# A change to a kernel

A Trainium2 kernel in raw Bass. Each change is traced through the code before it is run; then its result is given, and at the end why.

## The inputs

The reference program's inputs, by name, type and shape:

~~~text
L0_attn_a_x: float32 [4, 512, 128]
L0_attn_a_in_proj_w: float32 [256, 128]
L0_attn_a_conv_w: float32 [128, 8]
L0_attn_a_conv_b: float32 [128]
L0_attn_a_x_proj_w: float32 [40, 128]
L0_attn_a_dt_proj_w: float32 [128, 8]
L0_attn_a_dt_proj_b: float32 [128]
L0_attn_a_A_log: float32 [128, 16]
L0_attn_a_D_param: float32 [128]
L0_attn_a_out_proj_w: float32 [128, 128]
L0_attn_a_ln1_g: float32 [128]
L0_attn_a_ln1_b: float32 [128]
L0_attn_a_ln2_g: float32 [128]
L0_attn_a_ln2_b: float32 [128]
L0_attn_a_w1: float32 [512, 128]
L0_attn_a_b1: float32 [512]
L0_attn_a_w2: float32 [128, 512]
L0_attn_a_b2: float32 [128]
L0_attn_b_ln1_g: float32 [128]
L0_attn_b_ln1_b: float32 [128]
L0_attn_b_Wqkv: float32 [128, 384]
L0_attn_b_bqkv: float32 [384]
L0_attn_b_Wo: float32 [128, 128]
L0_attn_b_bo: float32 [128]
L0_attn_b_ln2_g: float32 [128]
L0_attn_b_ln2_b: float32 [128]
L0_attn_b_W1: float32 [128, 512]
L0_attn_b_b1: float32 [512]
L0_attn_b_W2: float32 [512, 128]
L0_attn_b_b2: float32 [128]
L0_ffn_gate_w: float32 [128, 24]
L0_ffn_gate_b: float32 [24]
L0_ffn_w1: float32 [24, 128, 512]
L0_ffn_b1: float32 [24, 512]
L0_ffn_w2: float32 [24, 512, 128]
L0_ffn_b2: float32 [24, 128]
~~~

## The kernel

This version passes the check below. Parts that the changes do not touch are left out, as marked.

~~~python
from contextlib import ExitStack
import numpy as np
import concourse.bass as bass
from concourse import mybir
P = 128
D = 128
NB = 4
T = 512
TT = T // P
NT = NB * TT
NS = 16
NCONV = 8
RANK = 8
FF = 512
FB = FF // P
NE = 24
# ... lines 17 to 19 left out
NH = 16
# ... lines 21 to 23 left out
AHEAD = 8
SKIP_AT, GATES_AT = 8, 28
ROW = D + 1
# ... lines 27 to 32 left out
LEAD = 4
# ... lines 34 to 44 left out
        self.bank = ctx.enter_context(nc.psum_tensor("bank", [P, 8, T], F32))
        self.X = self.sb("X", [P, NT, D])
        self.rows0 = self.sb("rows0", [P, NT, ROW])
        self.XN = self.rows0[:, :, 0:D]
        self.UN = self.sb("UN", [P, NT, D])
        self.ident = self.sb("ident", [P, P])
# ... lines 51 to 72 left out
    def tiles(self, k):
        return self.bank[:, k, :].rearrange("p (t n) -> p t n", n=P)
class Stage:
    def __init__(self, core, tag):
        self.core, self.tag, self.ctx = core, tag, ExitStack()
        self.leading, self.sems = [], []
# ... lines 79 to 105 left out
    def __init__(self, st, tag):
        self.st, self.tag = st, tag
# ... lines 108 to 114 left out
    def __init__(self, st, name, of=None):
        self.again = of is not None
        self.stats = of.stats if of else st.sb(name + "_stats", [P, NT, 6])
        self.mv = of.mv if of else st.sb(name + "_mv", [P, NT, 2])
        self.ve = st.sb(name + "_ve", [P, NT])
        self.rs = st.sb(name + "_rs", [P, NT])
        self.negmean = st.sb(name + "_negmean", [P, NT])
        self.shift = st.sb(name + "_shift", [P, NT])
        self.stats_done = of.stats_done if of else st.sem(name + "_stats_done")
        self.mean_var_ready = of.mean_var_ready if of else st.sem(name + "_mean_var_ready")
        self.var_eps_ready = st.sem(name + "_var_eps_ready")
        self.rstd_ready = st.sem(name + "_rstd_ready")
        self.shift_ready = st.sem(name + "_shift_ready")
        self.normed = st.sem(name + "_normed")
def apart(eng, core):
    eng.sem_inc(core.apart, 1)
def norm_stats(v, ln, src, b):
    tiles = range(b * TT, b * TT + TT)
    for i in tiles:
        v.bn_stats(ln.stats[:, i, :], src[:, i, :]).then_inc(ln.stats_done, 1)
    v.wait_ge(ln.stats_done, b * TT + TT)
    for i in tiles:
        v.bn_aggr(ln.mv[:, i, :], ln.stats[:, i, :]).then_inc(ln.mean_var_ready, 1)
def norm_apply(v, ln, src, dst, b):
    v.wait_ge(ln.mean_var_ready, b * TT + TT)
    v.wait_ge(ln.rstd_ready, b + 1)
    for i in range(b * TT, b * TT + TT):
        v.tensor_scalar(dst[:, i, :], src[:, i, :], ln.mv[:, i, 0:1], ln.rs[:, i:i + 1],
                        ALU.subtract, ALU.mult).then_inc(ln.normed, 1)
def norm_scalar(act, ln, src, dst, b):
    act.wait_ge(ln.shift_ready, b + 1)
    for i in range(b * TT, b * TT + TT):
        act.activation(dst[:, i, :], src[:, i, :], ACT.Identity, bias=ln.shift[:, i:i + 1],
                       scale=ln.rs[:, i:i + 1]).then_inc(ln.normed, 1)
def norm_pool(g, core, ln, b):
    c = slice(b * TT, b * TT + TT)
    g.wait_ge(ln.mean_var_ready, b * TT + TT)
    if ln.again:
        g.tensor_scalar(ln.ve[:, c], ln.mv[:, c, 1], 1.0 + EPS, EPS * EPS, ALU.mult, ALU.add).then_inc(ln.var_eps_ready, 1)
    else:
        g.tensor_scalar(ln.ve[:, c], ln.mv[:, c, 1], EPS, None, ALU.add).then_inc(ln.var_eps_ready, 1)
    g.tensor_scalar(ln.negmean[:, c], ln.mv[:, c, 0], -1.0, None, ALU.mult).then_inc(ln.var_eps_ready, 1)
    g.wait_ge(ln.var_eps_ready, 2 * b + 2)
    g.tensor_tensor(ln.rs[:, c], ln.ve[:, c], core.half[:, c], ALU.pow).then_inc(ln.rstd_ready, 1)
    g.wait_ge(ln.rstd_ready, b + 1)
    g.tensor_tensor(ln.shift[:, c], ln.negmean[:, c], ln.rs[:, c], ALU.mult).then_inc(ln.shift_ready, 1)
def row(x, i):
    return x[:, bass.ds(i, 1), :].rearrange("p a n -> p (a n)")
def combine(v, core, added, b, layer):
    tiles = range(b * TT, b * TT + TT)
    v.wait_ge(core.back_in[b], 16 * TOPK * layer)
    for k in range(TOPK):
        if k:
            v.wait_ge(added[0], b * TT + TT)
        for i in tiles:
# ... lines 170 to 177 stand in the diff
        self.gate_w, self.gate_b = sb("gate_w", [P, NE]), sb("gate_b", [P, NE])
        self.b1all = sb("b1all", [P, NE, FB])
# ... lines 180 to 260 left out
    def sync(self, sp):
        e, core = self, self.core
# ... lines 263 to 279 left out
        if e.layer == 2:
            for b in range(NB):
                sp.wait_ge(e.added[1], b * TT + TT)
# ... lines 283 to 291 stand in the diff
        if k == 0:
# ... lines 293 to 299 stand in the diff
        e, core = self, self.core
        for j in range(SLOT_TILES):
# ... lines 302 to 305 left out
    def copy(self, act, b):
        e = self
        act.wait_ge(e.turned, LEAD + b + 1)
        act.wait_ge(e.score_ready, LEAD + b - 1)
        act.activation(e.xT[:, b % 2, :], e.core.bank[:, e.T_BANK, :], ACT.Identity).then_inc(e.xT_ready, 1)
        act.activation(e.rows1[:, b * TT:b * TT + TT, 0:D], e.core.XN[:, b * TT:b * TT + TT, :],
                       ACT.Identity).then_inc(e.rows1_ready, 1)
    def scalar(self, act):
        e, core = self, self.core
# ... lines 315 to 342 left out
    def choose(self, v, b):
        e, c, p = self, slice(b * TT, b * TT + TT), b % 2
        v.wait_ge(e.score_ready, LEAD + b + 1)
        v.tensor_tensor(e.score[:, c, :], e.core.bank[:, e.R_BANK, 0:TT * NE].rearrange("p (t e) -> p t e", e=NE),
                        e.gate_b[:].unsqueeze(1).to_broadcast([P, TT, NE]), ALU.add).then_inc(e.score_biased, 1)
        v.wait_ge(e.score_biased, LEAD + b + 1)
        for i in range(b * TT, b * TT + TT):
            v.max(e.best[:, i, :], e.score[:, i, :]).then_inc(e.best_ready, 1)
        v.wait_ge(e.best_ready, b * TT + TT)
        for i in range(b * TT, b * TT + TT):
            v.max_index(e.best_at[:, i, :], e.best[:, i, :], e.score[:, i, :]).then_inc(e.best_at_ready, 1)
        v.wait_ge(e.best_at_ready, b * TT + TT)
        e.then(v, v.tensor_copy(e.expert[:, c, :], e.best_at[:, c, 0:TOPK]))
        e.then(v, v.tensor_tensor(e.chosen[:, p].rearrange("p t k e -> p (t k) e"),
                                  e.iota_e[:].unsqueeze(1).to_broadcast([P, TT * TOPK, NE]),
                                  e.expert[:, c, :].rearrange("p t k -> p (t k)").unsqueeze(2)
                                  .to_broadcast([P, TT * TOPK, NE]), ALU.is_equal))
        v.wait_ge(e.rank_ready, LEAD + b - 1)
        v.tensor_tensor(e.memberb[:, p], e.chosen[:, p, :, 0, :], e.chosen[:, p, :, 1, :], ALU.add).then_inc(e.member_ready, 1)
        v.wait_ge(e.member_ready, LEAD + b + 1)
        e.then(v, v.tensor_reduce(e.joined[:, p, :], e.memberb[:, p].rearrange("p t e -> p e t"), AX_X, ALU.add))
        if b == 0:
            v.wait_ge(e.carry_set, 1)
        v.tensor_tensor(e.carry[:, b + 1, :], e.carry[:, b, :], e.joined[:, p, :], ALU.add).then_inc(e.carry_ready, 1)
    def locate(self, v, b):
        e, c, p = self, slice(b * TT, b * TT + TT), b % 2
        v.wait_ge(e.rank_ready, LEAD + b + 1)
        v.tensor_tensor(e.place[:, p], e.core.bank[:, e.R_BANK, 2 * P:2 * P + TT * NE].rearrange("p (t e) -> p t e", e=NE),
                        e.base_e[:].unsqueeze(1).to_broadcast([P, TT, NE]), ALU.add).then_inc(e.place_ready, 1)
        v.wait_ge(e.place_ready, LEAD + b + 1)
        e.then(v, v.tensor_tensor(e.placed[:, p], e.chosen[:, p],
                                  e.place[:, p].unsqueeze(2).to_broadcast([P, TT, TOPK, NE]), ALU.mult))
        e.then(v, v.tensor_reduce(e.slotf[:, c, :], e.placed[:, p], AX_X, ALU.add))
        v.tensor_copy(e.slot[:, c, :], e.slotf[:, c, :]).then_inc(e.slot_ready, 1)
    def vector(self, v):
        e, core, X, XF = self, self.core, self.core.X, self.core.XN
        bank, layer = core.bank, e.layer
# ... lines 380 to 416 left out
        for j in range(SLOT_TILES + 3):
# ... lines 418 to 433 left out
            if j == GATES_AT:
                v.wait_ge(e.gexp_ready, 1)
                v.tensor_scalar(e.gsum[:], e.gexp[:], 1.0, None, ALU.add).then_inc(e.gate_step, 1)
                v.wait_ge(e.gate_step, 1)
                v.reciprocal(core.gate[:, 0, :], e.gsum[:]).then_inc(e.gate_step, 1)
            if j == GATES_AT + 1:
                v.wait_ge(e.gate_step, 2)
                v.tensor_tensor(core.gate[:, 1, :], e.gexp[:], core.gate[:, 0, :], ALU.mult).then_inc(e.gate_step, 1)
            if 0 <= j - SKIP_AT < NT:
                v.tensor_tensor(X[:, j - SKIP_AT, :], X[:, j - SKIP_AT, :], XF[:, j - SKIP_AT, :], ALU.add)\
                    .then_inc(e.skip_added, 1)
        v.wait_ge(e.gate_step, 3)
        v.wait_ge(e.skip_added, NT)
# ... lines 447 to 453 stand in the diff
            pe.wait_ge(e.gate_in, 32)
            pe.wait_ge(e.tables_in, 16 * TABLES)
        pe.wait_ge(e.ln_in.normed, b * TT + TT)
        pe.wait_ge(e.xT_ready, LEAD + b)
        for t in range(TT):
            tr = pe.transpose(core.tiles(e.T_BANK)[:, t, :], core.XN[:, b * TT + t, :], core.ident[:])
        tr.then_inc(e.turned, 1)
    def grade(self, pe, b):
        e, core = self, self.core
        pe.wait_ge(e.xT_ready, LEAD + b + 1)
        pe.wait_ge(e.place_ready, LEAD + b)
        for t in range(TT):
            mm = pe.matmul(core.bank[:, e.R_BANK, t * NE:t * NE + NE], e.xT[:, b % 2, t * P:t * P + P], e.gate_w[:],
                           start=True, stop=True)
        mm.then_inc(e.score_ready, 1)
    def rank(self, pe, b):
        e, p, r = self, b % 2, 2 * P
        flat = lambda x: x.rearrange("p t e -> p (t e)")
        out = e.core.bank[:, e.R_BANK, r:r + TT * NE]
        pe.wait_ge(e.member_ready, LEAD + b + 1)
        pe.matmul(out, e.below[:], flat(e.memberb[:, p]), start=True, stop=False, skip_group_check=True)
        for t in range(1, TT):
            pe.matmul(out[:, t * NE:], e.onesb[:], flat(e.memberb[:, p, 0:TT - t, :]), start=False, stop=False,
                      skip_group_check=True)
        if b == 0:
            pe.wait_ge(e.carry_set, 1)
        else:
            pe.wait_ge(e.carry_ready, LEAD + b)
        pe.matmul(out.rearrange("p (t e) -> p t e", e=NE), e.onesb[:], e.carry[:, b, :].unsqueeze(1).to_broadcast([P, TT, NE]),
                  start=False, stop=True, skip_group_check=True).then_inc(e.rank_ready, 1)
    def tensor(self, pe):
        e, core = self, self.core
        bank = core.bank
# ... lines 487 to 520 left out
def mamba(core, st):
    nc, io, bank, X = core.nc, core.io, core.bank, core.X
    win = st.sb("win", [P, 2 * D])
    convw = st.sb("convw", [P, NCONV])
    vec = st.sb("vec", [P, 7])
    LN1G, LN1B, CONVB, DTB, DSKIP, LN2G, LN2B = range(7)
# ... lines 527 to 530 left out
    w1 = st.sb("w1", [P, FF])
# ... lines 532 to 534 left out
    tabs = st.sb("tabs", [P, NE * D])
# ... lines 536 to 540 left out
    nothing = st.sb("nothing", [P, ZERO_ROWS * ROW])
# ... lines 542 to 545 left out
    XC = st.sb("XC", [P, NB, T])
    sz_rows1, bc_xT, dx_tiles = st.sb("sz_rows1", [P, NT * ROW]), st.sb("bc_xT", [P, 2 * T]), st.sb("dx_tiles", [P, AHEAD * ROW + 2 * FB * P])
    xpad = [x[:, 0:NCONV - 1 + T] for x in (spare, dx_tiles)]
    SZ, DX = batches(sz_rows1[:, 0:NB * T]), batches(dx_tiles[:, 0:NB * T])
    DELTA = st.sb("DELTA", [P, NB, T])
# ... lines 551 to 553 left out
    UN, UT = token_major(work[:, 0:NB, :]), work[:, NB:2 * NB, :]
# ... lines 555 to 562 left out
    YZ = DX
    hT = [work[:, FB * p:FB * p + FB, :] for p in range(2)]
    XA, UN2, UT2 = token_major(DELTA[:]), token_major(DX[:]), XC
    plain = XC[:].rearrange("p b n -> p (b n)")
    room = dict(scratch=spare, w1b=spare, rows1=sz_rows1[:], xT=bc_xT[:], b2all=tabs[:], xs=dx_tiles[:, 0:AHEAD * ROW],
                hid=dx_tiles[:, AHEAD * ROW:], ysb=plain[:, 0:4 * D], xsT=plain[:, 4 * D:6 * D])
# ... lines 569 to 571 left out
    a_exp, a_ready = st.sem("a_exp"), st.sem("a_ready")
    taps_ready, pick_ready = st.sem("taps_ready"), st.sem("pick_ready")
    ln_x, ln_2, ln_next = (Norm(st, n) for n in ("ln_x", "ln_2", "ln_next"))
    ln_1 = Norm(st, "ln_1", of=ln_x)
    TURN = (0, 1, 7, 3)
# ... lines 577 to 588 left out
    yz_ready, proj_ready, xa_ready, xa_added = map(st.sem, ("yz_ready", "proj_ready", "xa_ready", "xa_added"))
    xa_turned, xaT_ready, h1_ready, h1_relu = map(st.lead, ("xa_turned", "xaT_ready", "h1_ready", "h1_relu"))
    ffn_ready, x_done, b2_added = st.lead("ffn_ready"), st.lead("x_done"), st.sem("b2_added")
    e = Experts(core, st, 1, ln_next, room)
    with nc.Block() as block:
# ... lines 594 to 636 left out
        def _(g):
# ... lines 638 to 646 left out
            for k in range(NB * NS):
                if on_pool(k + 2):
                    g.wait_ge(b_copied, pool_drives(k + 3))
                    g.tensor_tensor(dbx[3], dbx[3], DX[:, (k + 2) // NS, :],
                                    ALU.mult).then_inc(pool_dbx_ready, 1)
# ... lines 652 to 654 left out
                g.tensor_tensor(hc[:, k % 4, :], h[:, k % 2, :], c_sb[:, k % 2, :], ALU.mult).then_inc(hc_ready, 1)
            for b in range(NB):
# ... lines 657 to 673 stand in the diff
            for b in range(2, NB):
                for k in range(TOPK):
                    e.send(g, b, k)
            e.gpsimd(g)
        @block.scalar
        def _(act):
# ... lines 680 to 682 left out
            def turned(b):
                act.wait_ge(un_turned, b + 1)
                act.activation(UT[:, b, :], bank[:, TURN[b], :], ACT.Identity, bias=vec[:, LN1B:LN1B + 1],
                               scale=vec[:, LN1G:LN1G + 1]).then_inc(uT_ready, 1)
# ... lines 687 to 728 left out
            for k in range(NB * NS):
                b, n = k // NS, k % NS
                act.wait_ge(h_ready, LEAD + k - 1)
                act.activation(decay[:, k % 2, :], DELTA[:, b, :], ACT.Exp, scale=a_neg[:, n:n + 1]).then_inc(decay_ready, 1)
                if on_pool(k + 2):
                    act.wait_ge(b_ready, LEAD + k + 3)
                    act.activation(dbx[3], bank[:, 4 + k % 2, :], ACT.Identity).then_inc(b_copied, 1)
                act.wait_ge(c_ready, LEAD + k + 1)
                act.wait_ge(hc_ready, LEAD + k - 1)
                act.activation(c_sb[:, k % 2, :], bank[:, 6 + k % 2, :], ACT.Identity).then_inc(c_copied, 1)
            def turned_xa(b):
                act.wait_ge(xa_turned, LEAD + b + 1)
# ... lines 741 to 764 stand in the diff
            def measure(b):
                v.wait_ge(x_in[b], 16)
                norm_stats(v, ln_x, X, b)
            measure(0)
            measure(1)
            norm_apply(v, ln_1, X, UN, 0)
            v.wait_ge(core.consts_in, 16)
            v.wait_ge(vec_in, 32)
            for j in range(PE_TAPS):
                v.tensor_scalar(taps[:, j, :], core.ident[:], convw[:, j:j + 1], None, ALU.mult).then_inc(taps_ready, 1)
            v.tensor_scalar(dskip[:], core.ident[:], vec[:, DSKIP:DSKIP + 1], None, ALU.mult).then_inc(taps_ready, 1)
# ... lines 776 to 837 left out
            def scan(k):
# ... lines 839 to 844 left out
                v.tensor_tensor_scan(h[:, k % 2, :], decay[:, k % 2, :], dbx[k % 4],
                                     0.0, ALU.mult, ALU.add).then_inc(h_ready, 1)
            def gate(b):
                v.wait_ge(hc_summed, LEAD + NS * b + NS)
                v.tensor_tensor(YZ[:, b, :], bank[:, b % 2, :], SZ[:, b, :], ALU.mult).then_inc(yz_ready, 1)
# ... lines 850 to 855 left out
                    gate(k // NS - 1)
# ... lines 857 to 882 stand in the diff
        @block.tensor
        def _(pe):
            pe.wait_ge(core.consts_in, 16)
            def turn(b):
                pe.wait_ge(ln_1.normed, b * TT + TT)
                for t in range(TT):
                    tr = pe.transpose(core.tiles(TURN[b])[:, t, :], UN[:, b * TT + t, :], core.ident[:])
                tr.then_inc(un_turned, 1)
            def project(b):
                pe.wait_ge(uT_ready, b + 1)
                pe.wait_ge(xpad_ready, LEAD + b)
                pe.matmul(bank[:, 4, :], win[:, 0:D], UT[:, b, :], start=True, stop=True).then_inc(xin_ready, 1)
                pe.wait_ge(sz_ready, LEAD + b)
                pe.matmul(bank[:, 5, :], win[:, D:2 * D], UT[:, b, :], start=True, stop=True).then_inc(z_ready, 1)
            def convolve(b):
                pe.wait_ge(xpad_ready, LEAD + b + 1)
                pe.wait_ge(late_done, LEAD + b - 1)
                for j in range(PE_TAPS):
                    mm = pe.matmul(bank[:, b % 2, :], taps[:, j, :], xpad[b % 2][:, j:j + T],
# ... lines 902 to 968 left out
            for b in range(NB):
                pe.wait_ge(yz_ready, b + 1)
                for t in range(TT):
                    mm = pe.matmul(core.tiles(4 + b)[:, t, :], YZ[:, b, t * P:t * P + P], wout[:], start=True, stop=True)
                mm.then_inc(proj_ready, 1)
            def turn_xa(b):
                pe.wait_ge(ln_2.normed, b * TT + TT)
                for t in range(TT):
                    tr = pe.transpose(core.tiles(b)[:, t, :], UN2[:, b * TT + t, :], core.ident[:])
                tr.then_inc(xa_turned, 1)
            def hidden(b):
                pe.wait_ge(xaT_ready, LEAD + b + 1)
                for f in range(FB):
                    if b == 0:
                        pe.wait_ge(xa_ready, f + 1)
# ... lines 984 to 1014 stand in the diff
                e.rank(pe, b)
            e.tensor(pe)
def attention(core, st):
    nc, io, bank, X = core.nc, core.io, core.bank, core.X
    UNITS = NB * NH // 4
# ... lines 1020 to 1026 left out
    vec = st.sb("vec", [P, 6])
    LN1G, LN1B, LN2G, LN2B, BQ, BK = range(6)
# ... lines 1029 to 1033 left out
    wo = st.sb("wo", [P, D])
    bo, b2 = st.sb("bo", [P, D]), st.sb("b2", [P, D])
    w1, b1 = st.sb("w1", [P, FF]), st.sb("b1", [P, FB])
    w2 = st.sb("w2", [P, FB, D])
    hide = st.sb("hide", [P, 2, 2, P], BF16)
    XB = core.XN
    v_tiles = st.sb("v_tiles", [P, AHEAD * ROW + 2 * FB * P])
    V = v_tiles[:, 0:NT * D].rearrange("p (t d) -> p t d", d=D)
    A = st.sb("A", [P, NT, D])
    turned = st.sb("turned", [P, 2, T])
    uT = [turned[:, p, :] for p in range(2)]
    front = st.sb("front", [P, 5 * T])
    qk = front[:, 3 * T:].rearrange("p (x n) -> p x n", n=T)
    tabs = st.sb("tabs", [P, NE * D])
    hT = [core.work[:, NB * p:NB * p + NB, :] for p in range(2)]
    ropes = A[:].rearrange("p (b t) d -> p b (t d)", t=TT)
    side, turnedqk = ([x[:, 2 * i:2 * i + 2, :] for x in (ropes, hT[1])] for i in range(2))
    va = [tabs[:, (4 + p) * T:(5 + p) * T].rearrange("p (t h c) -> p t h c", h=4, c=32) for p in range(2)]
    peak = [st.sb(f"peak{p}", [P, TT, 2, 2]) for p in range(2)]
    shift = [st.sb(f"shift{p}", [P, TT, 2, 64], BF16) for p in range(2)]
    low = [turned[:, 1, p * T // 2:(p + 1) * T // 2].bitcast(BF16) for p in range(2)]
    low_turned = bank[:, 6, 0:T // 2].bitcast(BF16)
    spread = st.sb("spread", [P, 4, P], BF16)
    UN = core.UN
    un_halves = UN[:].rearrange("p t d -> p (t d)").rearrange("p (k a n) -> p k a n", k=2, a=2)
    prob = [un_halves[:, 0], un_halves[:, 1], hT[1][:, 0:2, :], hT[1][:, 2:4, :], turn_odd[:]]
# ... lines 1060 to 1066 stand in the diff
    QS, KS = ([spaces[q // 2][:, 4 * (q % 2) + 2 * x:4 * (q % 2) + 2 * x + 2, :] for q in range(4)] for x in range(2))
    parts = [front[:, 0:3 * T].bitcast(BF16).rearrange("p (i n) -> p i n", n=T), hT[0][:].rearrange("p f n -> p (f n)").bitcast(BF16)
             .rearrange("p (i n) -> p i n", n=T)]
# ... lines 1070 to 1072 left out
    ln_0, ln_2, ln_next = (Norm(st, n) for n in ("ln_0", "ln_2", "ln_next"))
# ... lines 1074 to 1082 left out
    peak_scored, peak_read = st.lead("peak_scored"), st.lead("peak_read")
# ... lines 1084 to 1087 left out
    oT_ready, oT_turned, rsum_ready, a_ready = map(st.lead, ("oT_ready", "oT_turned", "rsum_ready", "a_ready"))
    at_turned, aT_ready, proj_ready, xa_ready, xa_added = map(st.sem, ("at_turned", "aT_ready", "proj_ready", "xa_ready", "xa_added"))
    xa_turned, xaT_ready, h1_ready, h1_gelu = map(st.lead, ("xa_turned", "xaT_ready", "h1_ready", "h1_gelu"))
    ffn_ready, x_done, bias_added = st.lead("ffn_ready"), st.lead("x_done"), st.sem("bias_added")
    part_copied, rest_ready = [st.sem(f"part_copied{n}") for n in range(2)], st.sem("rest_ready")
    PEAKS = [(3, (0,)), (3, (1,)), (2, (0,)), (2, (1,)), (1, (0, 1)), (0, (0, 1))]
    NP = 2 * len(PEAKS)
# ... lines 1095 to 1098 left out
    def sweep(eng, prepare, step):
# ... lines 1100 to 1105 left out
        for q in range(4):
            step(UNITS - 4 + q, UNITS // 4 - 1, q, min(2, 3 - q))
# ... lines 1108 to 1110 left out
    UT = A[:].rearrange("p (b t) d -> p b (t d)", t=TT)
    plain = A[:].rearrange("p t d -> p (t d)")
# ... lines 1113 to 1119 stand in the diff
            for dst, name in ((vec, "vec_b"), (wqkv, "wqkv")):
                sp.dma_start(dst[:], io[name]).then_inc(qkv_in, 16)
# ... lines 1122 to 1124 left out
            for dst, name in ((hide, "hide"), (spread, "spread"),
                              (wo, "wo"), (w1, "b_w1"), (b1, "b_b1_t")):
# ... lines 1127 to 1160 left out
            with sp.Fori(0, UNITS // 4 - 1) as i:
                for q in range(4):
# ... lines 1163 to 1169 stand in the diff
        def _(g):
            def times_cos(b):
# ... lines 1172 to 1174 left out
                for x in range(2):
                    g.wait_ge(rope_ready, LEAD + 2 * b + x - 3)
                    g.tensor_tensor(side[b % 2][:, x, :], qk[:, x, :], cos[:], ALU.mult).then_inc(cos_ready, 1)
# ... lines 1178 to 1212 left out
            g.wait_ge(ln_0.normed, NT)
            def step(u, p, bias=None):
                if bias is not None:
                    add_bias(bias)
                g.wait_ge(av_done[2], LEAD + u + 1)
                values(u + 2, p)
            for u in range(NB):
                step(u, u % 2, bias=u)
# ... lines 1221 to 1237 stand in the diff
            for b in range(2, NB):
                for k in range(TOPK):
                    e.send(g, b, k)
            e.gpsimd(g)
        @block.scalar
        def _(act):
            st.set_leads(act)
            def keep_uT(b):
                act.wait_ge(un_turned, LEAD + b + 1)
                act.wait_ge(v_ready, LEAD + b - 1)
                act.activation(uT[b % 2][:], bank[:, b, :], ACT.Identity, bias=vec[:, LN1B:LN1B + 1],
                               scale=vec[:, LN1G:LN1G + 1]).then_inc(uT_ready, 1)
            def keep_qk(b):
                for x in range(2):
# ... lines 1252 to 1254 left out
                    act.activation(qk[:, x, :], bank[:, 4 + x, :], ACT.Identity,
                                   bias=vec[:, BQ + x:BQ + x + 1]).then_inc(qk_ready, 1)
# ... lines 1257 to 1287 left out
            for b in range(NB):
                norm_scalar(act, ln_0, X, XB, b)
            act.preload_act_table(ACT.Exp)
            def keep_shift(u, p):
                act.wait_ge(shift_turned, LEAD + u + 1)
                act.activation(low[p][:], low_turned, ACT.Identity).then_inc(low_ready, 1)
            def keep_output(u):
# ... lines 1295 to 1300 stand in the diff
                for k in range(STEPS):
                    act.wait_ge(scored, LEAD + STEPS * u + k + 1)
                    act.wait_ge(av_done[k // 2], LEAD + u)
                    f = scores_of(q, k)
# ... lines 1305 to 1345 stand in the diff
            def join(b):
                combine(v, core, added, b, 1)
                v.wait_ge(added[1], b * TT + TT)
                norm_stats(v, ln_0, X, b)
            def times_sin(b):
                v.wait_ge(v_ready, LEAD + b + 1)
                v.tensor_tensor(V[:, b * TT:b * TT + TT, :], core.tiles(6),
                                bv[:].unsqueeze(1).to_broadcast([P, TT, D]), ALU.add).then_inc(v_kept, 1)
# ... lines 1354 to 1410 left out
            def normalise(u):
                v.wait_ge(oT_turned, LEAD + u + 1)
                o = core.tiles(6).rearrange("p t (h c) -> p t h c", c=32)
                v.reciprocal(rsum[:], o[:, :, :, HD]).then_inc(rsum_ready, 1)
                v.wait_ge(rsum_ready, LEAD + u + 1)
                apart(v, core)
# ... lines 1417 to 1422 stand in the diff
                    read_peaks(u + 2, p, 0)
                if more:
                    split_peaks(u + 1, 1 - p)
# ... lines 1426 to 1460 stand in the diff
        @block.tensor
        def _(pe):
            def turn_un(b):
                pe.wait_ge(ln_1.normed, b * TT + TT)
                for t in range(TT):
                    tr = pe.transpose(core.tiles(b)[:, t, :], UN[:, b * TT + t, :], core.ident[:])
                tr.then_inc(un_turned, 1)
            turn_un(0)
            for b in range(NB):
# ... lines 1470 to 1476 left out
                for t in range(TT):
                    mm = pe.matmul(core.tiles(6)[:, t, :], uT[b % 2][:, t * P:t * P + P], wqkv[:, 2 * D:],
# ... lines 1479 to 1536 left out
            def scores(u, q, k):
                f = scores_of(q, k)
                pe.wait_ge(exp_ready, LEAD + STEPS * u + k - 1)
                if k < 2:
                    mm = score(q, f, k, 0, 0)
                elif k < 4:
                    score(q, f, k - 2, 3, 0)
                    mm = score(q, f, k - 2, 1, P)
                else:
                    score(q, f, 0, 2, 0)
                    mm = score(q, f, 1, 2, 2 * P)
                mm.then_inc(scored, 1)
            def outputs(p, kt):
                w = T - kt * P
                for j in range(4):
                    a, s = j // 2, j % 2
                    k, col = ((s, 0), (2 + s, P), (4, 2 * P * s), (2 + s, 0))[kt]
                    mm = pe.matmul(bank[32 * j:32 * j + 32, 7, kt * P:], va[p][:, kt, j, :], prob[k][:, a, col:col + w],
                                   start=(kt == 0), stop=(kt == 2), skip_group_check=True)
                return mm
            def last_outputs(u, p):
                pe.wait_ge(exp_ready, LEAD + STEPS * u + 5)
                outputs(p, 2).then_inc(av_done[2], 1)
            def turn_output(u):
                pe.wait_ge(oT_ready, LEAD + u + 1)
# ... lines 1562 to 1572 stand in the diff
                    pe.wait_ge(unit_in[q2], 64 * (i2 + 1))
                coming_peaks(0)
                scores(u, q, 1)
                if not first:
                    last_outputs(u - 1, 1 - p)
# ... lines 1578 to 1587 left out
                if not first:
                    turn_output(u - 1)
# ... lines 1590 to 1593 left out
                if more:
                    turn_shift(u + 1, 1 - p)
# ... lines 1596 to 1652 stand in the diff
                e.rank(pe, b)
            e.tensor(pe)
def build(nc, io, out):
    with ExitStack() as ctx:
        core = Core(nc, ctx, io, out)
        st = Stage(core, "m")
# ... lines 1659 to 1661 left out
        st = Stage(core, "t")
# ... lines 1663 to 1692 left out
def layout(i):
    a = {k: np.asarray(v) for k, v in i.items()}
    A, B, E = "L0_attn_a_", "L0_attn_b_", "L0_ffn_"
# ... lines 1696 to 1709 left out
def kernel(**inputs):
# ... lines 1711 to 1714 left out
    io = {k: nc.dram_tensor(f"in_{k}", v.shape, mybir.dt.from_np(v.dtype), kind="ExternalInput").ap()
# ... lines 1716 to 1720 left out
~~~

## The check

Each version is built for the chip and then run in the instruction-level simulator with its race detector on. The run must end, and the outputs must be finite and agree with the reference within bounds. A version can fail by a data race, a semaphore race, a deadlock, NaN or inf, wrong values, a read of memory that it has not written, or a refusal by the build. The simulator fills memory that was never written with NaN and refuses most reads of bytes that still belong to an earlier tile.

## Change 1, to the kernel above

~~~diff
--- before.py
+++ after.py
@@ -170,8 +170,9 @@
             v.scalar_tensor_tensor(out=core.X[:, i, :], in0=core.back[k][:, i, :], scalar=core.gate[:, k, i:i + 1],
                                    in1=core.X[:, i, :], op0=ALU.mult, op1=ALU.add).then_inc(added[k], 1)
 class Experts:
-    def __init__(self, core, st, layer, ln_in, room):
+    def __init__(self, core, st, layer, ln_in, room, banks=(2, 3)):
         self.core, self.layer, self.ln_in = core, layer, ln_in
+        self.T_BANK, self.R_BANK = banks
         st = self.st = st.part(f"e{layer}")
         sb, sem, lead = st.sb, st.sem, st.lead
         self.gathered, self.counted = 16 * SLOT_TILES // AHEAD * (layer - 1), 16 * SLOT_TILES // 4 * (layer - 1)
@@ -283,9 +284,9 @@
                 sp.dma_start(core.out[b].rearrange("(t p) d -> p t d", p=P), core.X[:, b * TT:b * TT + TT, :])\
                     .then_inc(e.stored, 16)
             sp.wait_ge(e.stored, 16 * NB)
-    def send(self, g, b, k):
+    def send(self, g, b, k, tiles=range(TT)):
         e = self
-        if b == 0 and k == 0:
+        if b == 0 and k == 0 and 0 in tiles:
             g.wait_ge(e.core.zeroed, 16 * ZERO_LOADS)
             g.wait_ge(e.numbered, TOPK)
         g.wait_ge(e.slot_ready, b + 1)
@@ -293,7 +294,7 @@
             g.wait_ge(e.ln_in.normed, b * TT + TT)
         else:
             g.wait_ge(e.rows1_ready, b + 1)
-        for i in range(b * TT, b * TT + TT):
+        for i in (b * TT + t for t in tiles):
             g.indirect_dma_start(e.core.xrows, bass.IndirectOffsetOnAxis(e.slot[:, i, k:k + 1], 0),
                                  e.copies[k][:, i, :], None).then_inc(e.core.sent, 16)
     def gpsimd(self, g):
@@ -447,7 +448,6 @@
         if layer == 2:
             for b in range(NB):
                 combine(v, core, e.added, b, layer)
-    T_BANK, R_BANK = 2, 3
     def turn(self, pe, b):
         e, core = self, self.core
         if b == 0:
@@ -657,17 +657,30 @@
                 norm_pool(g, core, ln_2, b)
             g.wait_ge(ln_x.normed, NT)
             g.wait_ge(w_in, 16 * W_LOADS)
-            for b in range(NB):
+            def add_xa(b):
                 t = slice(b * TT, b * TT + TT)
                 g.tensor_tensor(X[:, t, :], X[:, t, :], XA[:, t, :], ALU.add).then_inc(b2_added, 1)
+            def add_b2(b):
+                t = slice(b * TT, b * TT + TT)
                 g.wait_ge(b2_added, b + 1)
                 g.tensor_tensor(X[:, t, :], X[:, t, :], b2[:].unsqueeze(1).to_broadcast([P, TT, D]),
                                 ALU.add).then_inc(xa_added, 1)
+            add_xa(0)
+            add_b2(0)
+            add_xa(1)
+            add_b2(1)
+            add_xa(2)
             norm_pool(g, core, ln_next, 0)
+            add_b2(2)
+            add_xa(3)
+            add_b2(3)
+            early, late = range(TT // 2), range(TT // 2, TT)
+            e.send(g, 0, 0, early)
             norm_pool(g, core, ln_next, 1)
-            e.send(g, 0, 0)
+            e.send(g, 0, 0, late)
+            e.send(g, 0, 1, early)
             norm_pool(g, core, ln_next, 2)
-            e.send(g, 0, 1)
+            e.send(g, 0, 1, late)
             e.send(g, 1, 0)
             norm_pool(g, core, ln_next, 3)
             e.send(g, 1, 1)
@@ -741,24 +754,24 @@
                 act.activation(UT2[:, b, :], bank[:, b, :], ACT.Identity, bias=vec[:, LN2B:LN2B + 1],
                                scale=vec[:, LN2G:LN2G + 1]).then_inc(xaT_ready, 1)
             act.wait_ge(proj_ready, NB)
-            norm_scalar(act, ln_2, XA, UN2, 0)
-            for b in range(1, NB):
-                norm_scalar(act, ln_2, XA, UN2, b)
-                turned_xa(b - 1)
             def bend(b):
                 act.wait_ge(ffn_ready, LEAD + b - 1)
                 for f in range(FB):
                     act.wait_ge(h1_ready, LEAD + FB * b + f + 1)
                     act.activation(hT[b % 2][:, f, :], bank[:, 4 + f, :], ACT.Relu,
                                    bias=b1[:, f:f + 1]).then_inc(h1_relu, 1)
+            turned_xa(0)
             bend(0)
-            turned_xa(NB - 1)
+            turned_xa(1)
             bend(1)
+            turned_xa(2)
+            turned_xa(3)
+            e.copy(act, 0)
             bend(2)
-            e.copy(act, 0)
+            e.copy(act, 1)
             bend(3)
-            for b in range(1, NB):
-                e.copy(act, b)
+            e.copy(act, 2)
+            e.copy(act, 3)
             e.scalar(act)
         @block.vector
         def _(v):
@@ -857,26 +870,42 @@
             gate(NB - 1)
             v.wait_ge(yz_ready, NB)
             e.number_rows(v)
-            for b in range(NB):
+            def add_skip(b):
                 v.wait_ge(proj_ready, b + 1)
                 v.tensor_tensor(XA[:, b * TT:b * TT + TT, :], core.tiles(4 + b), X1[:, b * TT:b * TT + TT, :],
                                 ALU.add).then_inc(xa_ready, 1)
+            def measure_xa(b):
                 v.wait_ge(xa_ready, b + 1)
                 norm_stats(v, ln_2, XA, b)
-            v.wait_ge(xa_added, NB)
+            add_skip(0)
+            measure_xa(0)
+            for b in range(1, NB):
+                add_skip(b)
+            norm_apply(v, ln_2, XA, UN2, 0)
+            measure_xa(1)
+            measure_xa(2)
+            norm_apply(v, ln_2, XA, UN2, 1)
+            measure_xa(3)
+            norm_apply(v, ln_2, XA, UN2, 2)
+            norm_apply(v, ln_2, XA, UN2, 3)
             def finish(b):
+                v.wait_ge(xa_added, b + 1)
                 v.wait_ge(ffn_ready, LEAD + b + 1)
                 v.tensor_tensor(X[:, b * TT:b * TT + TT, :], X[:, b * TT:b * TT + TT, :], core.tiles(b % 2),
                                 ALU.add).then_inc(x_done, 1)
                 v.wait_ge(x_done, LEAD + b + 1)
                 norm_stats(v, ln_next, X, b)
-            for b in range(NB):
+            finish(0)
+            norm_apply(v, ln_next, X, core.XN, 0)
+            e.choose(v, 0)
+            e.locate(v, 0)
+            finish(1)
+            norm_apply(v, ln_next, X, core.XN, 1)
+            for b in range(2, NB):
                 finish(b)
-                if b >= 1:
-                    e.choose(v, b - 1)
+                e.choose(v, b - 1)
+                e.locate(v, b - 1)
                 norm_apply(v, ln_next, X, core.XN, b)
-                if b >= 1:
-                    e.locate(v, b - 1)
             e.choose(v, NB - 1)
             e.locate(v, NB - 1)
             e.vector(v)
@@ -984,31 +1013,39 @@
                     pe.wait_ge(h1_relu, LEAD + FB * b + f - FB + 1)
                     pe.matmul(bank[:, 4 + f, :], w1[:, f * P:f * P + P], row(UT2, b),
                               start=True, stop=True).then_inc(h1_ready, 1)
-            def feed_forward(b, p):
+            def feed_forward(b, tiles=range(TT)):
+                p = b % 2
                 pe.wait_ge(h1_relu, LEAD + FB * b + FB)
                 pe.wait_ge(x_done, LEAD + b - 1)
-                for t in range(TT):
+                for t in tiles:
                     for f in range(FB):
                         mm = pe.matmul(core.tiles(p)[:, t, :], hT[p][:, f, t * P:t * P + P], w2[:, f, :],
                                        start=(f == 0), stop=(f == FB - 1))
-                mm.then_inc(ffn_ready, 1)
-            for b in range(NB - 1):
-                turn_xa(b)
+                if TT - 1 in tiles:
+                    mm.then_inc(ffn_ready, 1)
+            early, late = range(TT // 2), range(TT // 2, TT)
+            turn_xa(0)
             hidden(0)
-            turn_xa(NB - 1)
+            turn_xa(1)
+            feed_forward(0)
             hidden(1)
-            feed_forward(0, 0)
+            turn_xa(2)
+            turn_xa(3)
+            pe.wait_ge(xaT_ready, LEAD + 3)
+            e.turn(pe, 0)
+            feed_forward(1, early)
+            pe.wait_ge(xaT_ready, LEAD + NB)
+            e.grade(pe, 0)
+            feed_forward(1, late)
+            e.rank(pe, 0)
             hidden(2)
-            feed_forward(1, 1)
-            e.turn(pe, 0)
-            e.grade(pe, 0)
+            feed_forward(2, early)
+            e.turn(pe, 1)
+            feed_forward(2, late)
+            e.grade(pe, 1)
             hidden(3)
-            e.rank(pe, 0)
-            feed_forward(2, 0)
-            e.turn(pe, 1)
-            e.grade(pe, 1)
-            feed_forward(3, 1)
             e.rank(pe, 1)
+            feed_forward(3)
             for b in range(2, NB):
                 e.turn(pe, b)
                 e.grade(pe, b)
@@ -1060,7 +1097,6 @@
     token_major = lambda x: x.rearrange("p b (t d) -> p (b t) d", d=D)
     oT = turned[:, 0, :]
     rsum = st.sb("rsum", [P, TT, 4])
-    aT = uT
     XA = V
     spaces = [tabs[:, 0:4 * T].bitcast(BF16).rearrange("p (s n) -> p s n", n=T), hT[0][:].rearrange("p f n -> p (f n)").bitcast(BF16)
               .rearrange("p (s n) -> p s n", n=T)]
@@ -1113,7 +1149,12 @@
     spare = UN[:].rearrange("p t d -> p (t d)")
     room = dict(scratch=spare, w1b=spare, rows1=front[:, 0:NT * ROW], xT=turn_odd[:].rearrange("p a n -> p (a n)"), b2all=tabs[:],
                 xs=v_tiles[:, 0:AHEAD * ROW], hid=v_tiles[:, AHEAD * ROW:], ysb=plain[:, 0:4 * D], xsT=plain[:, 4 * D:6 * D])
-    e = Experts(core, st, 2, ln_next, room)
+    e = Experts(core, st, 2, ln_next, room, banks=(6, 7))
+    H_BANK = (4, 5, 2, 3)
+    places = tabs[:, 0:4 * T].rearrange("p (i n) -> p i n", n=T)
+    aT = [places[:, i, :] for i in (0, 1, 2, 3)]
+    UN2 = [places[:, i, :].rearrange("p (t d) -> p t d", d=D) for i in (3, 0, 1, 2)]
+    A_BANK, P_BANK, X_BANK = (0, 0, 0, 1), (1, 1, 1, 1), (0, 1, 0, 1)
     with nc.Block() as block:
         @block.sync
         def _(sp):
@@ -1163,7 +1204,7 @@
                     u = i * 4 + q
                     sp.wait_ge(scored, LEAD + STEPS * u + STEPS)
                     load(u + 4, q)
-            sp.wait_ge(proj_ready, 1)
+            sp.wait_ge(xa_turned, LEAD + NB)
             e.load_bias(sp)
             e.sync(sp)
         @block.gpsimd
@@ -1221,17 +1262,27 @@
             with g.Fori(2, UNITS // 2 - 1) as i:
                 for p in range(2):
                     step(i * 2 + p, p)
-            for b in range(NB):
-                norm_pool(g, core, ln_2, b)
             g.wait_ge(bias_added, 2 * NB)
-            for b in range(NB):
-                g.tensor_tensor(X[:, b * TT:b * TT + TT, :], X[:, b * TT:b * TT + TT, :],
-                                XA[:, b * TT:b * TT + TT, :], ALU.add).then_inc(xa_added, 1)
+            def add_xa(b):
+                t = slice(b * TT, b * TT + TT)
+                g.wait_ge(xa_ready, b + 1)
+                g.tensor_tensor(X[:, t, :], X[:, t, :], XA[:, t, :], ALU.add).then_inc(xa_added, 1)
+            norm_pool(g, core, ln_2, 0)
+            norm_pool(g, core, ln_2, 1)
+            add_xa(0)
+            norm_pool(g, core, ln_2, 2)
+            add_xa(1)
+            add_xa(2)
+            norm_pool(g, core, ln_2, 3)
             norm_pool(g, core, ln_next, 0)
+            add_xa(3)
+            early, late = range(TT // 2), range(TT // 2, TT)
+            e.send(g, 0, 0, early)
             norm_pool(g, core, ln_next, 1)
-            e.send(g, 0, 0)
+            e.send(g, 0, 0, late)
+            e.send(g, 0, 1, early)
             norm_pool(g, core, ln_next, 2)
-            e.send(g, 0, 1)
+            e.send(g, 0, 1, late)
             e.send(g, 1, 0)
             norm_pool(g, core, ln_next, 3)
             e.send(g, 1, 1)
@@ -1295,6 +1346,13 @@
                 act.wait_ge(av_done[2], LEAD + u + 1)
                 act.wait_ge(oT_turned, LEAD + u)
                 act.activation(oT[:], bank[:, 7, :], ACT.Identity).then_inc(oT_ready, 1)
+            def turned_a(b):
+                act.wait_ge(at_turned, b + 1)
+                act.activation(aT[b], bank[:, A_BANK[b], :], ACT.Identity).then_inc(aT_ready, 1)
+            def turned_xa(b):
+                act.wait_ge(xa_turned, LEAD + b + 1)
+                act.activation(UT[:, b, :], bank[:, X_BANK[b], :], ACT.Identity, bias=vec[:, LN2B:LN2B + 1],
+                               scale=vec[:, LN2G:LN2G + 1]).then_inc(xaT_ready, 1)
             def prepare():
                 keep_shift(0, 0)
             def step(u, i, q, more, first=False):
@@ -1305,41 +1363,32 @@
                     act.activation(prob[k], bank[:, f:f + 2, :], ACT.Exp, scale=SCALE).then_inc(exp_ready, 1)
                     if k == 1 and not first:
                         keep_output(u - 1)
+                    if more == 1 and k % 2 == 0:
+                        turned_a(k // 2)
+                    if more == 0 and k in (1, 3, 4):
+                        turned_xa((1, 3, 4).index(k))
                 if more:
                     keep_shift(u + 1, 1 - q % 2)
             sweep(act, prepare, step)
             keep_output(UNITS - 1)
             act.preload_act_table(ACT.Gelu)
             act.wait_ge(w_in, 16 * W_LOADS)
-            for b in range(NB):
-                act.wait_ge(at_turned, b + 1)
-                if b >= 2:
-                    act.wait_ge(proj_ready, b - 1)
-                act.activation(aT[b % 2][:], bank[:, b, :], ACT.Identity).then_inc(aT_ready, 1)
-            act.wait_ge(proj_ready, NB)
-            def turned_xa(b):
-                act.wait_ge(xa_turned, LEAD + b + 1)
-                act.activation(UT[:, b, :], bank[:, b, :], ACT.Identity, bias=vec[:, LN2B:LN2B + 1],
-                               scale=vec[:, LN2G:LN2G + 1]).then_inc(xaT_ready, 1)
-            act.wait_ge(a_ready, LEAD + UNITS)
-            norm_scalar(act, ln_2, XA, UN, 0)
-            for b in range(1, NB):
-                norm_scalar(act, ln_2, XA, UN, b)
-                turned_xa(b - 1)
             def bend(b):
                 act.wait_ge(ffn_ready, LEAD + b - 1)
                 for f in range(FB):
                     act.wait_ge(h1_ready, LEAD + FB * b + f + 1)
-                    act.activation(hT[b % 2][:, f, :], bank[:, 4 + f, :], ACT.Gelu,
+                    act.activation(hT[b % 2][:, f, :], bank[:, H_BANK[f], :], ACT.Gelu,
                                    bias=b1[:, f:f + 1]).then_inc(h1_gelu, 1)
             bend(0)
-            turned_xa(NB - 1)
+            turned_a(3)
             bend(1)
+            turned_xa(3)
+            e.copy(act, 0)
             bend(2)
-            e.copy(act, 0)
+            e.copy(act, 1)
             bend(3)
-            for b in range(1, NB):
-                e.copy(act, b)
+            e.copy(act, 2)
+            e.copy(act, 3)
             e.scalar(act)
         @block.vector
         def _(v):
@@ -1417,6 +1466,22 @@
                 v.tensor_tensor(A[:, bass.ds(u // 4 * TT, TT), bass.ds(u % 4 * 32, 32)]
                                 .rearrange("p t (h d) -> p t h d", d=HD), o[:, :, :, 0:HD],
                                 rsum[:].unsqueeze(3).to_broadcast([P, TT, 4, HD]), ALU.mult).then_inc(a_ready, 1)
+            def add_skip(b):
+                t = slice(b * TT, b * TT + TT)
+                if b == 0:
+                    v.wait_ge(bias_added, 2 * NB)
+                v.wait_ge(proj_ready, b + 1)
+                v.tensor_tensor(XA[:, t, :], core.tiles(P_BANK[b]), XB[:, t, :], ALU.add).then_inc(xa_ready, 1)
+            def measure_xa(b):
+                v.wait_ge(xa_ready, b + 1)
+                norm_stats(v, ln_2, XA, b)
+            def scale_xa(b):
+                v.wait_ge(ln_2.mean_var_ready, b * TT + TT)
+                v.wait_ge(ln_2.rstd_ready, b + 1)
+                for t in range(TT):
+                    i = b * TT + t
+                    v.tensor_scalar(UN2[b][:, t, :], XA[:, i, :], ln_2.mv[:, i, 0:1], ln_2.rs[:, i:i + 1],
+                                    ALU.subtract, ALU.mult).then_inc(ln_2.normed, 1)
             def step(u, i, q, more, first=False):
                 p = q % 2
                 if more > 1:
@@ -1426,35 +1491,48 @@
                 if more > 1:
                     for n in range(1, 4):
                         read_peaks(u + 2, p, n)
+                if more == 1:
+                    add_skip(0)
+                    measure_xa(0)
+                if more == 0:
+                    add_skip(2)
+                    measure_xa(2)
+                    scale_xa(1)
                 if not first:
                     normalise(u - 1)
+                if more == 1:
+                    add_skip(1)
+                    measure_xa(1)
+                    scale_xa(0)
+                if more == 0:
+                    scale_xa(2)
                 if more > 1:
                     for n in range(4, len(PEAKS)):
                         read_peaks(u + 2, p, n)
             sweep(v, prepare, step)
             normalise(UNITS - 1)
             e.number_rows(v)
-            v.wait_ge(bias_added, 2 * NB)
-            for b in range(NB):
-                v.wait_ge(proj_ready, b + 1)
-                v.tensor_tensor(XA[:, b * TT:b * TT + TT, :], core.tiles(4 + b), XB[:, b * TT:b * TT + TT, :],
-                                ALU.add).then_inc(xa_ready, 1)
-                v.wait_ge(xa_ready, b + 1)
-                norm_stats(v, ln_2, XA, b)
-            v.wait_ge(xa_added, NB)
+            add_skip(3)
+            measure_xa(3)
+            scale_xa(3)
             def finish(b):
+                v.wait_ge(xa_added, b + 1)
                 v.wait_ge(ffn_ready, LEAD + b + 1)
                 v.tensor_tensor(X[:, b * TT:b * TT + TT, :], X[:, b * TT:b * TT + TT, :], core.tiles(b % 2),
                                 ALU.add).then_inc(x_done, 1)
                 v.wait_ge(x_done, LEAD + b + 1)
                 norm_stats(v, ln_next, X, b)
-            for b in range(NB):
+            finish(0)
+            norm_apply(v, ln_next, X, core.XN, 0)
+            e.choose(v, 0)
+            e.locate(v, 0)
+            finish(1)
+            norm_apply(v, ln_next, X, core.XN, 1)
+            for b in range(2, NB):
                 finish(b)
-                if b >= 1:
-                    e.choose(v, b - 1)
+                e.choose(v, b - 1)
+                e.locate(v, b - 1)
                 norm_apply(v, ln_next, X, core.XN, b)
-                if b >= 1:
-                    e.locate(v, b - 1)
             e.choose(v, NB - 1)
             e.locate(v, NB - 1)
             e.vector(v)
@@ -1562,11 +1640,39 @@
                 for t in range(TT):
                     mm = pe.transpose(core.tiles(6)[:, t, :], oT[:, t * P:t * P + P], core.ident[:])
                 mm.then_inc(oT_turned, 1)
+            def turn_a(b):
+                if b == 0:
+                    pe.wait_ge(peak_read, LEAD + NP * UNITS)
+                pe.wait_ge(a_ready, LEAD + 4 * b + 4)
+                pe.wait_ge(aT_ready, b)
+                for t in range(TT):
+                    tr = pe.transpose(core.tiles(A_BANK[b])[:, t, :], A[:, b * TT + t, :], core.ident[:])
+                tr.then_inc(at_turned, 1)
+            def project_a(b):
+                pe.wait_ge(aT_ready, b + 1)
+                pe.wait_ge(xa_ready, b)
+                for t in range(TT):
+                    mm = pe.matmul(core.tiles(P_BANK[b])[:, t, :], aT[b][:, t * P:t * P + P], wo[:], start=True, stop=True)
+                mm.then_inc(proj_ready, 1)
+            def turn_xa(b):
+                pe.wait_ge(ln_2.normed, b * TT + TT)
+                pe.wait_ge(aT_ready, 3)
+                pe.wait_ge(xa_ready, (1, 3, 3, 4)[b])
+                pe.wait_ge(xaT_ready, LEAD + (0, 0, 1, 2)[b])
+                for t in range(TT):
+                    tr = pe.transpose(core.tiles(X_BANK[b])[:, t, :], UN2[b][:, t, :], core.ident[:])
+                tr.then_inc(xa_turned, 1)
             def step(u, i, q, more, first=False):
                 p, (i2, q2) = q % 2, after(i, q, 2)
                 def coming_peaks(n):
                     if more > 1:
                         peaks(u + 2, q2, n)
+                    elif more == 1 and n < 5:
+                        (turn_a, project_a)[n % 2](n // 2)
+                    elif more == 0 and n == 0:
+                        project_a(2)
+                    elif more == 0 and n in (1, 2, 5):
+                        turn_xa((1, 2, 5).index(n))
                 pe.wait_ge(low_ready, LEAD + u + 1)
                 scores(u, q, 0)
                 if more > 1:
@@ -1596,57 +1702,48 @@
                 outputs(p, 3).then_inc(av_done[1], 1)
                 coming_peaks(5)
             sweep(pe, prepare, step)
-            last_outputs(UNITS - 1, 1)
-            pe.wait_ge(a_ready, LEAD + UNITS - 1)
-            turn_output(UNITS - 1)
-            pe.wait_ge(a_ready, LEAD + UNITS)
-            for b in range(NB):
-                for t in range(TT):
-                    tr = pe.transpose(core.tiles(b)[:, t, :], A[:, b * TT + t, :], core.ident[:])
-                tr.then_inc(at_turned, 1)
-            for b in range(NB):
-                pe.wait_ge(aT_ready, b + 1)
-                for t in range(TT):
-                    mm = pe.matmul(core.tiles(4 + b)[:, t, :], aT[b % 2][:, t * P:t * P + P], wo[:], start=True, stop=True)
-                mm.then_inc(proj_ready, 1)
-            def turn_xa(b):
-                pe.wait_ge(ln_2.normed, b * TT + TT)
-                for t in range(TT):
-                    tr = pe.transpose(core.tiles(b)[:, t, :], UN[:, b * TT + t, :], core.ident[:])
-                tr.then_inc(xa_turned, 1)
             def hidden(b):
                 pe.wait_ge(xaT_ready, LEAD + b + 1)
                 for f in range(FB):
-                    if b == 0:
-                        pe.wait_ge(xa_ready, f + 1)
                     pe.wait_ge(h1_gelu, LEAD + FB * b + f - FB + 1)
-                    pe.matmul(bank[:, 4 + f, :], w1[:, f * P:f * P + P], row(UT, b),
+                    pe.matmul(bank[:, H_BANK[f], :], w1[:, f * P:f * P + P], row(UT, b),
                               start=True, stop=True).then_inc(h1_ready, 1)
-            def feed_forward(b, p):
+            def feed_forward(b, tiles=range(TT)):
+                p = b % 2
                 pe.wait_ge(h1_gelu, LEAD + FB * b + FB)
                 pe.wait_ge(x_done, LEAD + b - 1)
-                for t in range(TT):
+                for t in tiles:
                     for f in range(FB):
                         mm = pe.matmul(core.tiles(p)[:, t, :], hT[p][:, f, t * P:t * P + P], w2[:, f, :],
                                        start=(f == 0), stop=(f == FB - 1))
-                mm.then_inc(ffn_ready, 1)
-            for b in range(NB - 1):
-                turn_xa(b)
+                if TT - 1 in tiles:
+                    mm.then_inc(ffn_ready, 1)
+            early, late = range(TT // 2), range(TT // 2, TT)
+            last_outputs(UNITS - 1, 1)
             hidden(0)
-            turn_xa(NB - 1)
+            pe.wait_ge(a_ready, LEAD + UNITS - 1)
+            turn_output(UNITS - 1)
+            pe.wait_ge(xaT_ready, LEAD + 3)
+            turn_a(3)
+            feed_forward(0)
+            project_a(3)
             hidden(1)
-            feed_forward(0, 0)
+            turn_xa(3)
+            pe.wait_ge(xaT_ready, LEAD + 3)
+            e.turn(pe, 0)
+            feed_forward(1, early)
+            pe.wait_ge(xaT_ready, LEAD + NB)
+            e.grade(pe, 0)
+            feed_forward(1, late)
+            e.rank(pe, 0)
             hidden(2)
-            feed_forward(1, 1)
-            e.turn(pe, 0)
-            e.grade(pe, 0)
+            feed_forward(2, early)
+            e.turn(pe, 1)
+            feed_forward(2, late)
+            e.grade(pe, 1)
             hidden(3)
-            e.rank(pe, 0)
-            feed_forward(2, 0)
-            e.turn(pe, 1)
-            e.grade(pe, 1)
-            feed_forward(3, 1)
             e.rank(pe, 1)
+            feed_forward(3)
             for b in range(2, NB):
                 e.turn(pe, b)
                 e.grade(pe, b)
~~~

### Trace

1. The hunks, in order.
- `Experts` takes `banks`. The T/R banks are 2/3 in mamba and 6/7 in attention, and the class constants go.
- `send` takes `tiles` and splits batch 0 into `early` and `late`.
- Mamba Pool: `add_xa`/`add_b2` on X, `b2_added`, `xa_added`, interleaved with `norm_pool`.
- Mamba Scalar: `norm_scalar` on ln_2 goes; `turned_xa`, `bend` and `e.copy` are reordered.
- Mamba Vector: `add_skip`, `measure_xa` and `norm_apply(ln_2)` into UN2; `finish` waits `xa_added` per batch.
- Mamba Tensor: new order, split `feed_forward`, waits on `xaT_ready`.
- Attention set-up: `H_BANK` (4,5,2,3), `places` in tabs, `aT`, `UN2`, `A_BANK` (0,0,0,1), `P_BANK` all 1, `X_BANK` (0,1,0,1).
- Attention Sync: `load_bias` waits for `xa_turned`.
- Attention Pool, Scalar, Vector and Tensor: projection and second norm move into the steps with `more` 1 and 0; the tail is reordered.

2. `send`. `early` is tiles 0 and 1, `late` is 2 and 3. The first call contains 0 and waits for `zeroed` and `numbered`; later calls follow it on Pool. Batch 0 still sends four tiles per k, so `sent` keeps its total. Closed.

3. Mamba Pool and Vector. Does a `finish` need an add placed behind something it feeds? `norm_pool(ln_next, 0)` needs `finish(0)`, which needs `xa_added` 1, incremented earlier by `add_b2(0)`. `finish(1)` needs 2, also earlier. `add_b2(2)` and `add_b2(3)` come before the first send. That send needs `slot_ready` 1 from `locate(0)`, which Vector runs before `finish(1)`. No cycle. UN2 aliases YZ (both DX), but all four `add_skip` calls wait for `proj_ready` up to 4 before `norm_apply(v, ln_2, XA, UN2, 0)`, so the projection reads are over.

4. Mamba banks. `turn_xa(b)` writes bank b. `feed_forward(0)` into bank 0 follows `hidden(0)`, which waits for `xaT_ready` LEAD+1. `feed_forward(1, early)` into bank 1 follows `hidden(1)`, which waits for LEAD+2. `e.turn(pe, 0)` into bank 2 follows the wait LEAD+3. `e.grade(pe, 0)` into bank 3 follows LEAD+NB. Each wait matches the bank it frees.

5. Mamba cycles. Scalar: `turned_xa(0)`, `bend(0)`, `turned_xa(1)`, `bend(1)`, `turned_xa(2)`, `turned_xa(3)`, `copy(0)`. Tensor supplies `turn_xa(0)`, `hidden(0)`, `turn_xa(1)`, `feed_forward(0)`, `hidden(1)`, `turn_xa(2)`, `turn_xa(3)`, `e.turn(0)`. `grade(0)` needs `copy(0)`, and `rank(0)` needs `choose(0)`, which needs only `grade(0)`. Later, `feed_forward(2, late)` releases `finish(2)`, after which `choose(1)` supplies the member counts for `rank(1)`; `feed_forward(3)` needs `bend(3)`, which waits for `ffn_ready` LEAD+2, already given. Closed.

6. Attention, unit 14 (`more` 1). Tensor runs `turn_a(0)`, `project_a(0)`, `turn_a(1)`, `project_a(1)`, `turn_a(2)` for n 0 to 4. `turn_a(0)` waits for `peak_read` LEAD+192, which is 12 reads for 16 units. Bank 0 is rewritten only after `aT_ready` b, and bank 1 only after `xa_ready` b. `turn_a(2)` needs A of units 8 to 11, and `normalise(11)` ran in step 12. The places of n = 1 to 4 among `scores(2..4)` are in lines left out, so that part of the cycle check cannot be finished. The visible Scalar calls after k = 0, 2 and 4 agree with the order.

7. `places` against q/k. `tabs[:, 0:4 * T]` as BF16 is eight slots: units with q = 0 and 1, so units 12 and 13 last. Units 14 and 15 use `hT[0]`. Unit 12's and 13's score reads precede the Tensor instruction that raises `at_turned`, and matmuls complete in program order. `va` starts at 4T, outside `places`. `UN2[0]` is place 3. `turned_a(3)` rewrites it after `at_turned` 4, behind `turn_xa(0)` on Tensor. `UN2[1]`, `UN2[2]` and `UN2[3]` are places 0, 1 and 2, written after `proj_ready` 3, when the three matching projections are over.

8. Unit 15 (`more` 0). `project_a(2)` needs `aT_ready` 3 and `xa_ready` 2. `turn_xa(0)` uses bank 0 after `aT_ready` 3. `turn_xa(1)` uses bank 1 after `xa_ready` 3. `turn_xa(2)` returns to bank 0 after `xaT_ready` LEAD+1. `turned_xa` writes A batches 0 to 2, while `normalise(14)` writes batch 3. XA overlays V, whose batches 0 to 2 serve units up to 11. Closed.

9. Attention tail up to the second norm. `hidden(0)` follows `last_outputs(UNITS - 1, 1)`, which waits for all exponentials. `pe.wait_ge(xaT_ready, LEAD + 3)` covers batches 0 to 2, so `turn_a(3)` may take bank 1 and `feed_forward(0)` bank 0. `project_a(3)` waits for `aT_ready` 4 before overwriting bank 1. `turn_xa(3)` then waits for `xa_ready` 4, so Vector's read of that projection is over. It writes `X_BANK[3]`, bank 1.

10. Who frees bank 1 again? Its reader is Scalar's `turned_xa(3)`: `act.activation(UT[:, b, :], bank[:, X_BANK[b], :], ...)`, which raises `xaT_ready` to LEAD+4. The next writer on Tensor is `feed_forward(1, early)`, with `p = b % 2`, into `core.tiles(1)`, tiles 0 and 1. Between them stand `pe.wait_ge(xaT_ready, LEAD + 3)` and `e.turn(pe, 0)`. The wait LEAD+3 was already met before `turn_a(3)`. The wait `LEAD + NB` comes only after `feed_forward(1, early)`.

11. Could another wait imply the read is finished? `feed_forward(1)` waits for `h1_gelu` LEAD+8, raised by `bend(1)`, which Scalar issues before `turned_xa(3)`. `x_done` LEAD+0 says nothing. `e.turn(0)` waits for `ln_next.normed` 4, reached through `finish(0)`: `xa_added` 1, `ffn_ready` LEAD+1 and Vector's own `scale_xa(3)`, with `norm_pool(ln_next, 0)`. None depends on `turned_xa(3)`. Its `xT_ready` wait is LEAD+0, before any copy. `gate_in` and `tables_in` are raised by loads whose lines are left out; the Sync wait printed before `e.load_bias(sp)` is `xa_turned` LEAD+4, a Tensor count that says the transpose is written, not that it was read. So nothing printed orders the read of bank 1 with the matmul into it. In mamba the same position is sound because batch 3 sits in bank 3.

12. Consequence. The matmul covers the first two tiles of the same bank on all partitions while Scalar may read it. The Trainium skill's page "PSUM — Partial Sum Buffer" says that a TensorE write and a ScalarE read in one bank and quadrant at once collide, and that the hardware does not arbitrate. In time the Vector chain through `finish(0)` is long and the activation would often be done first, but this is timing, not an ordering.

13. The rest. The expert banks 6 and 7: `e.turn(0)` follows Vector's last read of bank 6 through `ln_next.normed`, and `e.grade(0)` follows Scalar's read of bank 7 through `copy(0)`. `load_bias` overwrites tabs after `xa_turned` LEAD+4, when `UN2[3]`, `aT[3]` and va have been read. No fault here.

14. Weighing. The one fault found is the missing order on bank 1 between `turned_xa(3)` and `feed_forward(1, early)` in attention. It needs no particular values, and a race detector that follows semaphores should report it whatever the timing. A deadlock from the unseen placement of n = 1 to 4 is the lesser risk. The forecast is a data race.

Verdict before the run: it fails with a data race (chance of passing: 10 in 100).

### Result

The version failed with a data race.

~~~text
PsumBankConflict: PSUM bank conflict (core 0): PE WRITE(bank) and the earlier Activation READ(bank) both use PSUM bank 1, partitions 0-31, and nothing orders them: the earlier instruction is Activation instruction #624 and engine PE is only synchronized with Activation instructions through #623.
Prior Instruction I-10898 : ACT Activation wait:S[t_xa_turned]>=8 out=[dt.float32@t_A_set+1536:[[2048, 128], [1, 512]]] in=[dt.float32@bank_set+512:[[4096, 128], [1, 512]], dt.float32@t_vec_set+3:[[6, 128], [1, 1]], dt.float32@t_vec_set+2:[[6, 128], [1, 1]], 0] func=ActivationFunctionType.Identity  update:S[t_xaT_ready]++1
Current Instruction I-17178 :  PE Matmult wait:S[t_x_done]>=4 out=[dt.float32@bank_set+512:[[4096, 128], [1, 128]]] in=[dt.float32@t_w2_set:[[512, 128], [1, 128]], dt.float32@work_set+2048:[[4096, 128], [1, 128]]] start_tensor_calc=True stop_tensor_calc=False tile_size=(128, 128) tile_position=(0, 0) 
~~~

## Trying a fix

Step 10 names the fault. The Activation read waiting for `t_xa_turned` 8 is attention's `turned_xa(3)`, bank 1, into `A` from 1536. The Matmult waiting for `t_x_done` 4 opens `feed_forward(1, early)`. #623, the furthest ordered instruction, is by Scalar's order the last Gelu of `bend(1)`.

~~~diff
--- before.py
+++ after.py
@@ -1730,5 +1730,5 @@
             hidden(1)
             turn_xa(3)
-            pe.wait_ge(xaT_ready, LEAD + 3)
+            pe.wait_ge(xaT_ready, LEAD + NB)
             e.turn(pe, 0)
             feed_forward(1, early)
~~~

`xaT_ready` reaches LEAD+NB only when `turned_xa(3)` has read bank 1, so the matmul into it is ordered. No cycle arises: Scalar needs only `hidden(1)` and `turn_xa(3)`, both issued earlier on Tensor. Mamba keeps batch 3 in bank 3 and needs no edit. The later equal wait becomes harmless. The remaining risk is a second conflict in the experts' tail or in lines left out; a pass is more likely. Chance of passing: 82 in 100.

The patched version passed the check.

The run confirms that the wait for LEAD+NB orders Scalar's read before the matmul; it was not run on a chip. The patch cures the fault. It gives up the overlap of `e.turn(pe, 0)`, into bank 6, with that read; the wait could stand just after that call. "Scalar needs only `hidden(1)` and `turn_xa(3)`" is too narrow: `turned_a(3)` also needs `turn_a(3)`, likewise issued earlier.

## Why change 1 failed

A write into a PSUM bank must be ordered after the last reads that other engines make in the quadrants it writes, either by a wait that counts those reads or through a chain of waits that implies them. The rule comes from the message and the PSUM page. By that page an overlap on the chip raises `PSUM_COLLISION` and the read mostly returns wrong data.

Before the change `turn_xa(b)` used bank b: batch 3 sat in bank 3, and `hidden(1)` waited for batch 1's read of bank 1 ahead of `feed_forward(1, 1)`.

The trace in hindsight. Steps 10 and 11 decided it, and they hold: they named both instructions and the waits between them.

Step 6 left the cycle check open because the places of n = 1 to 4 stand in left-out lines; the patched version passes with the same order, which settles that doubt for the check. Step 11 also met `gate_in` and `tables_in`, whose loads are left out; the message shows that they do not order the read. Step 12's remark on timing was not tested.

To carry over. When a change folds several batches into fewer PSUM banks, list each bank's last reader and match the semaphore value that this reader raises with a wait standing before the next writer, or find a chain of other waits that implies the read is over. A wait one count short proves by itself only that the earlier batches were read.
